# A change to a kernel

A Trainium2 kernel in raw Bass. Each change is traced through the code before it is run; then its result is given, and at the end why.

## The inputs

The reference program's inputs, by name, type and shape:

~~~text
x: float32 [8, 128, 16, 16]
L0_conv_Wq: float32 [128, 128]
L0_conv_bq: float32 [128]
L0_conv_Wk: float32 [128, 128]
L0_conv_bk: float32 [128]
L0_conv_Wv: float32 [128, 128]
L0_conv_bv: float32 [128]
L1_conv_w_in: float32 [256, 128]
L1_conv_b_in: float32 [256]
L1_conv_dw_w: float32 [224, 1, 7, 7]
L1_conv_dw_b: float32 [224]
L1_conv_pw0_w: float32 [64, 32]
L1_conv_pw0_b: float32 [64]
L1_conv_pw1_w: float32 [128, 64]
L1_conv_pw1_b: float32 [128]
L1_conv_w_out: float32 [128, 128]
L1_conv_b_out: float32 [128]
~~~

## The kernel

This version passes the check below. Parts that the changes do not touch are left out, as marked.

~~~python
from contextlib import ExitStack
import concourse.bass as bass
from concourse import mybir
F32 = mybir.dt.float32
ALU = mybir.AluOpType
ACT = mybir.ActivationFunctionType
AX_X = mybir.AxisListType.X
C = 128
B, H, W = 8, 16, 16
HW = H * W
S = 4
GN = 4
K = 7
PAD = K // 2
BW = B * W
CH = 512
NCH = 4
IPC = CH // HW
EPS = 1e-5
OFF_BLOCK = -1e30
POOL_CHUNKS = (0, 1, 2)
WARM = (0, 5, 3, 2, 4, 4)
WARM_START = 9
WARM_CONV = 4
PACKS_AFTER = 3
WARM_STATS = 6
DIMS = (C // 4, C // 2, C)
T = 2
CPT = C // (T * H)
SIDE = C // T
GCH = T * CPT
RCH = T * GCH
ROUNDS = [(s, n) for s in range(3) for n in range(DIMS[s] // RCH)]
NR = len(ROUNDS)
NG = NR * T
SETS = 2
TAP_ORDER = (3, 0, 1, 2, 4, 5, 6)
ROUNDS_OF = [[r for r, (s, _) in enumerate(ROUNDS) if s == st] for st in range(3)]
# ... lines 39 to 42 left out
POOL_BACK = 11
NARROW = 4
WIDE = NR - NARROW
SPREAD_PER_ROUND = 2
POOL_INPUTS = range(6)
X1_BY_PE = 3
DVE_INB = 2
HALF = C // 2
EARLY_DW2 = 4
EARLY = [("wq", C), ("wk", C), ("wv", C), ("wv_rows", C), ("ident", C), ("offmask", C),
         ("bq", 1), ("bk", 1), ("bv", 1), ("b_inA", 1), ("b_inB", 1), ("pw0_b", 1), ("pw1_b", 1),
         ("b_out", 1), ("eps", 1), ("own", CPT), ("dw_b", NG)]
LATE = [("w_in", 2 * C), ("pw0", DIMS[1]), ("pw1", C), ("w_outA", C), ("w_outB", C)]
def columns(layout):
    at, out = 0, {}
    for name, n in layout:
        out[name] = (at, at + n)
        at += n
    return out, at
E_COL, E_N = columns(EARLY)
L_COL, L_N = columns(LATE)
def in_place(n, j, i, c):
    return n * RCH + j + T * (CPT * i + c)
def out_place(n, i, j, c):
    return n * RCH + i + T * (CPT * j + c)
def build(nc, x, gavg, early, late, taps, narrow, out):
    with ExitStack() as ctx:
        def sb(name, shape, dt=F32):
            return ctx.enter_context(nc.sbuf_tensor(name, shape, dt))
        def sem(name):
            return ctx.enter_context(nc.semaphore(name))
        x_sb = sb("x_sb", [C, B, H, W])
        x1 = sb("x1", [C, B, H, W])
        x1n = sb("x1n", [C, B, HW])
        g_sb = sb("g_sb", [C, 2, C])
        e_sb = sb("e_sb", [C, E_N])
        l_sb = sb("l_sb", [C, L_N])
        toep = sb("toep", [C, NR, T, K, SIDE])
        tcol = sb("tcol", [C, NARROW, T, K, H])
        abcA = sb("abcA", [C, H, BW])
        abcB = sb("abcB", [C, H, BW])
# ... lines 84 to 91 left out
        hot = sb("hot", [C, C])
        st = sb("st", [C, B, 6])
        colsum = sb("colsum", [C, B, H, S])
        sums = sb("sums", [C, 2, B, H])
        pairs = sb("pairs", [C, len(POOL_CHUNKS) * IPC, HW // 2])
        dev2 = sb("dev2", [C, B, 2])
        within2 = sb("within2", [C, B, 2])
        rowsum2 = sb("rowsum2", [C, B, H // S, 2, S])
        std = sb("std", [C, B])
        warm = sb("warm", [C, 3])
# ... lines 102 to 119 left out
        msum = sb("msum", [C, B])
        m2 = sb("m2", [C, B])
# ... lines 122 to 130 left out
        std2 = sb("std2", [C, B])
        ocen = sb("ocen", [C, B, H])
        shift = sb("shift", [C, B, H])
        xo = sb("xo", [C, H, W])
        ob = sb("ob", [C, B, H])
        a2 = sb("a2", [C, B])
        bank = [ctx.enter_context(nc.psum_tensor(f"bank{i}", [C, CH], F32)) for i in range(8)]
        psM, psV, psD = bank[6], bank[7], bank[4]
        psQ, psK, psVt, psS = bank[0], bank[1], bank[2], bank[3]
        psP, psO = bank[4], bank[0]
        psWG, psVG = bank[5], bank[1]
        unread = bank[5]
        def ecol(name, rows=C):
            a, b = E_COL[name]
            return e_sb[0:rows, a:b]
        def lcol(name, rows=C):
            a, b = L_COL[name]
            return l_sb[0:rows, a:b]
        hot_done = sem("hot_done")
        x_in = [sem(f"x_in{b}") for b in range(B)]
        gavg_in, early_in, late_in = sem("gavg_in"), sem("early_in"), sem("late_in")
        taps_in = [sem(f"taps_in{r}") for r in range(WIDE)]
        narrow_in, spread_done = sem("narrow_in"), sem("spread_done")
        pairs_done, colsum_pool, colsum_dve = sem("pairs_done"), sem("colsum_pool"), sem("colsum_dve")
        dev_ps, within2_done = sem("dev_ps"), sem("within2_done")
        stats_done, mean_ps, dev2_done, var_ps = sem("stats_done"), sem("mean_ps"), sem("dev2_done"), sem("var_ps")
        rowsum_pool = sem("rowsum_pool")
        wvg_ps, wvg_done, vg_ps, vg_done = sem("wvg_ps"), sem("wvg_done"), sem("vg_ps"), sem("vg_done")
        nmax_done, pTsum_done, xsum_done = sem("nmax_done"), sem("pTsum_done"), sem("xsum_done")
        std_done, std2_done = sem("std_done"), sem("std2_done")
# ... lines 161 to 164 left out
        mean2_ps, within_done, yq_done, var2_ps = sem("mean2_ps"), sem("within_done"), sem("yq_done"), sem("var2_ps")
        xrow_done, yrow_done = sem("xrow_done"), sem("yrow_done")
        vbias_done = sem("vbias_done")
        x1n_done = sem("x1n_done")
        inA_ps, inB_ps, inA_act, inA_dve = sem("inA_ps"), sem("inB_ps"), sem("inA_act"), sem("inA_dve")
        inB_act, inB_dve = sem("inB_act"), sem("inB_dve")
        cin_in = [sem(f"cin_in{g}") for g in range(NG)]
        conv_ps, conv_act, conv_dve = sem("conv_ps"), sem("conv_act"), sem("conv_dve")
        dw_in = [sem(f"dw_in{r}") for r in range(NR)]
# ... lines 174 to 182 left out
        dve_step = sem("dve_step")
        def pair(t, k):
            return t[:, :, k * IPC * W:(k + 1) * IPC * W]
        def by_image(t, k):
            return pair(t, k).rearrange("p h (b w) -> p b h w", w=W)
        def image(t, b):
            return t[:, :, b * W:(b + 1) * W]
        def rows(t):
            return t.rearrange("p (b h w) -> p b h w", b=IPC, h=H)
        def both(t):
            return t.rearrange("p (h m) -> p h m", h=H)
        def quarter(k):
            return slice(k * DIMS[0], (k + 1) * DIMS[0])
        def half(k):
            return slice(k % 2 * HALF, (k % 2 + 1) * HALF)
        def pw_bank(k):
            return bank[4 + k]
        def out_bank(k):
            return bank[k]
        STEPS = [(0, 6), (1, 7), (4, 2), (5, 3)]
        POOL_H2 = (6, 7, 3)
        DVE_H2 = (0, 1, 2, 4, 5)
        def out_count(b):
            return [image for step in STEPS for image in step].index(b) + 1
        def conv_bank(r, i):
            return bank[r % SETS * T + i]
        ACT_BANKS, DVE_BANKS = range(T // 2), range(T // 2, T)
        PER = T // 2
        def source(r, j):
            s, n = ROUNDS[r]
            tile, first = ((abcA, DIMS[0]), (abcA, 2 * DIMS[0]), (abcB, 0))[s]
            at = first + in_place(n, j, 0, 0)
            return tile[at:at + T * (GCH - 1) + 1:T]
        def target(r, i):
            s, n = ROUNDS[r]
            at = out_place(n, i, 0, 0)
            return dw[s][at:at + T * (GCH - 1) + 1:T]
        def wait_evicted(eng, r, i):
            if i in ACT_BANKS:
                eng.wait_ge(conv_act, r * PER + i + 1)
            else:
                eng.wait_ge(conv_dve, r * PER + i - PER + 1)
        def send_back(eng, r, i, done):
            wait_evicted(eng, r, i)
            eng.dma_start(target(r, i), cout[:, r * T + i, :]).then_inc(done, 16)
        def wait_back(eng, rounds):
            for r in rounds:
                if r < POOL_BACK:
                    eng.wait_ge(dw_in_pool[r], 16 * T)
                elif r < NR - 1:
                    eng.wait_ge(dw_in[r], 16 * T)
                else:
                    eng.wait_ge(dw_in[r], 16 * PER)
                    eng.wait_ge(dw_in_act, 16 * PER)
        def by_pool(r, j):
            return r in POOL_INPUTS and j == 1
        def send_in(eng, r, j, done):
            eng.dma_start(cin[:, r * T + j, :], source(r, j)).then_inc(done, 16)
        def wait_inA(eng):
            eng.wait_ge(inA_act, NCH)
            eng.wait_ge(inA_dve, 1)
        def wait_inB(eng):
            eng.wait_ge(inB_dve, DVE_INB)
            eng.wait_ge(inB_act, NCH - DVE_INB)
        def conv_bias(r, i):
            at = E_COL["dw_b"][0] + r * T + i
            return e_sb[:, at:at + 1]
        def load_image(eng, b):
            eng.dma_start(x_sb[:, b].rearrange("c h w -> c (h w)"), x[b].rearrange("c h w -> c (h w)")
                          ).then_inc(x_in[b], 16)
        def wait_pair(eng, k):
            for b in range(k * IPC, (k + 1) * IPC):
                eng.wait_ge(x_in[b], 16)
        def store(eng, lo, hi, done):
            eng.dma_start(out[lo:hi].rearrange("b c h w -> c b (h w)"),
                          x1[:, lo:hi].rearrange("c b h w -> c b (h w)")).then_inc(done, 16)
        block = ctx.enter_context(nc.Block())
        @block.sync
        def _(sp):
            for b in range(0, B, 2):
                load_image(sp, b)
            sp.wait_ge(x_in[PACKS_AFTER], 16)
            sp.dma_start(e_sb[:, :], early).then_inc(early_in, 16)
            sp.dma_start(l_sb[:, :], late).then_inc(late_in, 16)
            for r in range(WIDE):
                sp.dma_start(toep[:, r], taps[:, r]).then_inc(taps_in[r], 16)
            sp.dma_start(tcol[:, :, :, :, :], narrow).then_inc(narrow_in, 16)
            for r in range(NR):
                if r == 0:
                    wait_inA(sp)
                elif r == ROUNDS_OF[2][0]:
                    wait_inB(sp)
                for j in range(T):
                    if not by_pool(r, j):
                        send_in(sp, r, j, cin_in[r * T + j])
            for r in range(POOL_BACK, NR - 1):
                for i in range(T):
                    send_back(sp, r, i, dw_in[r])
            for i in DVE_BANKS:
                send_back(sp, NR - 1, i, dw_in[NR - 1])
            sp.wait_ge(y_done[0], 1)
            store(sp, 0, 2, stored)
            sp.wait_ge(y_done[1], 1)
            store(sp, 6, 8, stored)
            sp.wait_ge(y_done[1], 2)
            store(sp, 4, 6, stored)
            sp.wait_ge(stored, 16 * 3)
        @block.gpsimd
        def _(pool):
            for n, k in enumerate(POOL_CHUNKS):
                im, half = slice(k * IPC, (k + 1) * IPC), slice(n * IPC, (n + 1) * IPC)
                wait_pair(pool, k)
                xs = x_sb[:, im].rearrange("p b h w -> p (b h w)").rearrange("p (n s) -> p n s", s=2)
                nc.gpsimd.tensor_tensor(pairs[:, half], xs[:, :, 0], xs[:, :, 1], ALU.add).then_inc(pairs_done, 1)
                pool.wait_ge(pairs_done, n + 1)
                ps = pairs[:, half].rearrange("p b n -> p (b n)").rearrange("p (n s) -> p n s", s=2)
                nc.gpsimd.tensor_tensor(colsum[:, im].rearrange("p b h v -> p (b h v)"), ps[:, :, 0], ps[:, :, 1],
                                        ALU.add).then_inc(colsum_pool, 1)
            def row_sums(lo, hi):
                cs = colsum[:, lo:hi].rearrange("p b (u t s) v -> p (b u) t (s v)", t=2, s=S // 2)
                rs = rowsum2[:, lo:hi].rearrange("p b u s v -> p (b u) s v")
                nc.gpsimd.tensor_tensor(rs.rearrange("p n s v -> p n (s v)"), cs[:, :, 0], cs[:, :, 1], ALU.add
                                        ).then_inc(rowsum_pool, 1)
                pool.wait_ge(rowsum_pool, 1 if lo == 0 else 3)
                nc.gpsimd.tensor_tensor(sums[:, 0, lo:hi].rearrange("p b (u v) -> p (b u) v", v=S), rs[:, :, 0], rs[:, :, 1],
                                        ALU.add).then_inc(rowsum_pool, 1)
            pool.wait_ge(colsum_pool, len(POOL_CHUNKS))
            row_sums(0, len(POOL_CHUNKS) * IPC)
            pool.wait_ge(colsum_dve, 1)
            row_sums(len(POOL_CHUNKS) * IPC, B)
            for r in POOL_INPUTS:
                if r == POOL_INPUTS[0]:
                    wait_inA(pool)
                send_in(pool, r, 1, cin_in[r * T + 1])
            for r in range(POOL_BACK):
                for i in range(T):
                    send_back(pool, r, i, dw_in_pool[r])
            pool.wait_ge(p1_done, NCH)
            wait_back(pool, ROUNDS_OF[2][EARLY_DW2:])
            for n, b in enumerate(POOL_H2):
                k = b // IPC
                if n:
                    pool.wait_ge(h2b_pool, n)
                nc.gpsimd.tensor_tensor(h2b[HALF:C, k // 2, b % IPC], image(p1[HALF:C, k], b % IPC), image(dw[2][HALF:C], b),
                                        ALU.mult).then_inc(h2b_pool, 1)
        @block.scalar
        def _(act):
            for b in range(1, B, 2):
                load_image(act, b)
            act.dma_start(g_sb[:, :, :], gavg).then_inc(gavg_in, 16)
            act.wait_ge(gavg_in, 16)
            nc.scalar.activation(warm[:, 0:1], g_sb[:, 0, 0:1], ACT.Sqrt)
            act.wait_ge(dev_ps, 1)
            nc.scalar.activation(dev2[:, :, :].rearrange("p b s -> p (b s)"), psD[:, 0:2 * B], ACT.Square,
                                 scale=float(HW // 32)).then_inc(dev2_done, 1)
            act.wait_ge(early_in, 16)
            act.wait_ge(var_ps, 1)
            nc.scalar.activation(std[:, :], psV[:, 0:B], ACT.Sqrt, bias=ecol("eps"), scale=4.0 / HW).then_inc(std_done, 1)
            nc.scalar.activation(warm[:, 1:2], g_sb[:, 0, 0:1], ACT.Exp)
            act.wait_ge(qk_ps, 1)
            nc.scalar.activation(q_sb[:, :], psQ[:, 0:C], ACT.Identity, bias=ecol("bq")).then_inc(q_done, 1)
            act.wait_ge(wvg_ps, 1)
            nc.scalar.copy(wvg_sb[:, :], psWG[:, 0:C]).then_inc(wvg_done, 1)
            act.wait_ge(nmax_done, 1)
            nc.scalar.activation(probs[:, :], psS[:, 0:C], ACT.Exp, bias=nmax[:, :], accum_out=rsum[:, :]
                                 ).then_inc(exp_done, 1)
            act.wait_ge(v_ps, 1)
            nc.scalar.copy(v_sb[:, :], psVt[:, 0:C]).then_inc(v_done, 1)
            act.wait_ge(vg_ps, 1)
            nc.scalar.activation(vg_sb[:, :], psVG[:, 0:C], ACT.Copy, scale=float(W)).then_inc(vg_done, 1)
            nc.scalar.activation(warm[:, 2:3], g_sb[:, 0, 0:1], ACT.Sqrt)
            act.wait_ge(vbias_done, 1)
            act.wait_ge(yrow_done, 1)
            nc.scalar.activation(o_sb[:, :, :].rearrange("p b h -> p (b h)"), psO[:, 0:C], ACT.Identity,
                                 bias=vbias[:, 0:1], scale=float(W)).then_inc(o_done, 1)
            act.wait_ge(var2_ps, 1)
            nc.scalar.activation(std2[:, :], psV[:, 0:B], ACT.Sqrt, bias=ecol("eps"), scale=8.0 / (GN * HW)
                                 ).then_inc(std2_done, 1)
            for k in range(NCH - 1):
                act.wait_ge(inA_ps, k + 1)
                nc.scalar.activation(by_image(abcA, k), rows(bank[k][:, :]), ACT.Identity, bias=ecol("b_inA")
                                     ).then_inc(inA_act, 1)
            act.wait_ge(inA_ps, NCH + 1)
            nc.scalar.activation(image(abcA, B - 1), rows(bank[2 * NCH - 1][:, :])[:, 0], ACT.Identity,
                                 bias=ecol("b_inA")).then_inc(inA_act, 1)
            for k in range(DVE_INB, NCH):
                act.wait_ge(inB_ps, k + 1)
                nc.scalar.activation(by_image(abcB, k), rows(bank[4 + k][:, :]), ACT.Identity, bias=ecol("b_inB")
                                     ).then_inc(inB_act, 1)
            def first_product(k):
                act.wait_ge(pw1_ps, k + 1)
                nc.scalar.activation(p1[:, k].rearrange("p h m -> p (h m)"), pw_bank(k)[:, :], ACT.Identity,
                                     bias=ecol("pw1_b")).then_inc(p1_done, 1)
            def spread(n):
                r, c = n // CPT, n % CPT
                nc.scalar.activation(
                    toep[:, WIDE + r].rearrange("p j k s -> p (j k) s")[:, :, c * H:(c + 1) * H],
                    tcol[:, r].rearrange("p j k o -> p (j k) o"), ACT.Copy,
                    scale=e_sb[:, E_COL["own"][0] + c:E_COL["own"][0] + c + 1]).then_inc(spread_done, 1)
            act.wait_ge(narrow_in, 16)
            for r in range(NR):
                for i in ACT_BANKS:
                    act.wait_ge(conv_ps, r * T + i + 1)
                    nc.scalar.activation(cout[:, r * T + i, :], conv_bank(r, i)[:, 0:BW], ACT.Identity,
                                         bias=conv_bias(r, i)).then_inc(conv_act, 1)
                for n in range(r * SPREAD_PER_ROUND, min((r + 1) * SPREAD_PER_ROUND, NARROW * CPT)):
                    spread(n)
# ... lines 390 to 404 left out
        def _(dve):
            steps = [0]
            def mark(ins):
                steps[0] += 1
                ins.then_inc(dve_step, 1)
                return steps[0]
            def link(ins):
                dve.wait_ge(dve_step, mark(ins))
            nc.vector.memset(hot[:, :], 1.0).then_inc(hot_done, 1)
            for b in range(B):
                dve.wait_ge(x_in[b], 16)
                nc.vector.bn_stats(st[:, b, :], x_sb[:, b, :, :].rearrange("p h w -> p (h w)")).then_inc(stats_done, 1)
            def column_sums(k):
                im = slice(k * IPC, (k + 1) * IPC)
                return nc.vector.tensor_reduce(
                    colsum[:, im], x_sb[:, im].rearrange("p b h (v s) -> p b h v s", s=S), AX_X, ALU.add)
            column_sums(3).then_inc(colsum_dve, 1)
            dve.wait_ge(stats_done, B)
            nc.vector.tensor_scalar(within2[:, :, :], st[:, :, 2:6:3], 0.5, None, ALU.mult).then_inc(within2_done, 1)
            dve.wait_ge(mean_ps, 1)
            dve.wait_ge(rowsum_pool, 4)
            def centre(half):
                return nc.vector.scalar_tensor_tensor(
                    centred[:, half, :, :], sums[:, half, :, :], 1.0 / H,
                    psM[:, 0:B].unsqueeze(2).to_broadcast([C, B, H]), ALU.mult, ALU.subtract)
            def normalise(half):
                nc.vector.tensor_tensor(normed[:, half, :, :], centred[:, half, :, :],
                                        a1[:, :].unsqueeze(2).to_broadcast([C, B, H]), ALU.mult
                                        ).then_inc(normed_done, 1)
            link(centre(0))
            dve.wait_ge(std_done, 1)
            link(nc.vector.reciprocal(a1[:, :], std[:, :]))
            normalise(0)
            dve.wait_ge(colsum_dve, 1)
            link(nc.vector.tensor_reduce(sums[:, 1, :, :], colsum[:, :, :, :], AX_X, ALU.add))
            nc.vector.tensor_tensor(mdiff[:, :], st[:, :, 1], st[:, :, 4], ALU.subtract)
            nc.vector.tensor_tensor(msum[:, :], st[:, :, 1], st[:, :, 4], ALU.add)
            nc.vector.tensor_tensor(m2[:, :], st[:, :, 2], st[:, :, 5], ALU.add)
            dve.wait_ge(early_in, 16)
            for n, times in enumerate((W, W * H, 4 * W)):
                nc.vector.tensor_scalar(vbias[:, n:n + 1], ecol("bv"), float(times), None, ALU.mult).then_inc(vbias_done, 1)
            dve.wait_ge(qk_ps, 2)
            nc.vector.tensor_scalar(k_sb[:, :], psK[:, 0:C], ecol("bk"), float(C) ** -0.5, ALU.add, ALU.mult
# ... lines 448 to 452 left out
            dve.wait_ge(score_ps, 1)
            nc.vector.tensor_reduce(nmax[:, :], psS[:, 0:C], AX_X, ALU.max, negate=True).then_inc(nmax_done, 1)
            normalise(1)
            nc.vector.tensor_scalar(xsum[:, :], msum[:, :], HW / 2.0 / W, vbias[:, 1:2], ALU.mult, ALU.add
# ... lines 457 to 473 left out
            nc.vector.scalar_tensor_tensor(
                yrow[:, :, :].rearrange("p b h -> p (b h)"), psO[:, 0:C], 4.0 * W,
                xrow[:, :, :].rearrange("p b h -> p (b h)"), ALU.mult, ALU.add).then_inc(yrow_done, 1)
            dve.wait_ge(dve_step, rsq_there)
            within_there = mark(nc.vector.scalar_tensor_tensor(within[:, :], rsq[:, :], -1.0 / W, m2[:, :],
                                                               ALU.mult, ALU.add))
            dve.wait_ge(yrow_done, 1)
            dve.wait_ge(mean2_ps, 1)
            yd_there = mark(nc.vector.scalar_tensor_tensor(
                yd[:, :, :], psM[:, 0:B].unsqueeze(2).to_broadcast([C, B, H]), -32.0 / (GN * H), yrow[:, :, :],
                ALU.mult, ALU.add))
            dve.wait_ge(dve_step, within_there)
            nc.vector.tensor_scalar(within[:, :], within[:, :], 0.0, None, ALU.max).then_inc(within_done, 1)
            dve.wait_ge(dve_step, yd_there)
            link(nc.vector.tensor_tensor(yd2[:, :, :], yd[:, :, :], yd[:, :, :], ALU.mult))
            nc.vector.tensor_reduce(yq[:, :], yd2[:, :, :], AX_X, ALU.add).then_inc(yq_done, 1)
            dve.wait_ge(o_done, 1)
            link(nc.vector.scalar_tensor_tensor(
                ocen[:, :, :], psM[:, 0:B].unsqueeze(2).to_broadcast([C, B, H]), -8.0 / (GN * H), o_sb[:, :, :],
                ALU.mult, ALU.add))
            xo_there = mark(nc.vector.tensor_tensor(xo[:, :, :], x_sb[:, 0], ocen[:, 0, :].unsqueeze(2).to_broadcast([C, H, W]),
                                                    ALU.add))
            dve.wait_ge(std2_done, 1)
            link(nc.vector.reciprocal(a2[:, :], std2[:, :]))
            dve.wait_ge(dve_step, xo_there)
            nc.vector.tensor_scalar(x1n[:, 0, :], xo[:, :, :].rearrange("p h w -> p (h w)"), a2[:, 0:1], None, ALU.mult
                                    ).then_inc(x1n_done, 1)
            link(nc.vector.tensor_tensor(shift[:, :, :], ocen[:, :, :], a2[:, :].unsqueeze(2).to_broadcast([C, B, H]),
                                         ALU.mult))
            for b in range(1, B):
                nc.vector.scalar_tensor_tensor(
                    x1n[:, b, :].rearrange("p (h w) -> p h w", h=H), x_sb[:, b], a2[:, b:b + 1],
                    shift[:, b, :].unsqueeze(2).to_broadcast([C, H, W]), ALU.mult, ALU.add).then_inc(x1n_done, 1)
            dve.wait_ge(inA_ps, NCH)
            nc.vector.tensor_scalar(image(abcA, B - IPC), rows(bank[NCH - 1][:, :])[:, 0], ecol("b_inA"), None, ALU.add
                                    ).then_inc(inA_dve, 1)
            for k in range(DVE_INB):
                dve.wait_ge(inB_ps, k + 1)
                nc.vector.tensor_scalar(by_image(abcB, k), rows(bank[4 + k][:, :]), ecol("b_inB"), None, ALU.add
                                        ).then_inc(inB_dve, 1)
            link(nc.vector.tensor_scalar(ob[:, :, :], o_sb[:, :, :], ecol("b_out"), None, ALU.add))
            def bias_residual(k):
                im = slice(k * IPC, (k + 1) * IPC)
                nc.vector.tensor_tensor(
                    x1[:, im].rearrange("p b h w -> p (b h) w"), x_sb[:, im].rearrange("p b h w -> p (b h) w"),
                    ob[:, im].rearrange("p b h -> p (b h)").unsqueeze(2).to_broadcast([C, IPC * H, W]),
                    ALU.add).then_inc(x1_biased, 1)
            def evict(r):
                for i in DVE_BANKS:
                    dve.wait_ge(conv_ps, r * T + i + 1)
                    nc.vector.tensor_scalar(cout[:, r * T + i, :], conv_bank(r, i)[:, 0:BW], conv_bias(r, i), None,
                                            ALU.add).then_inc(conv_dve, 1)
            def make_h0(k):
                nc.vector.tensor_tensor(h0[quarter(k)], pair(abcA[0:DIMS[0]], k), pair(dw[0][0:DIMS[0]], k),
                                        ALU.mult).then_inc(h0_done, 1)
            def make_h1(k):
                dve.wait_ge(pw0_ps, k + 1)
                nc.vector.scalar_tensor_tensor(
                    h1[half(k), k // 2], both(pw_bank(k)[0:DIMS[1], :]), ecol("pw0_b", DIMS[1]),
                    pair(dw[1][0:DIMS[1]], k), ALU.add, ALU.mult).then_inc(h1_done, 1)
# ... lines 534 to 566 left out
        def _(pe):
            mm = nc.tensor.matmul
            gavg, less_own = g_sb[:, 0, :], g_sb[:, 1, :]
            def keep_warm(n, to=unread):
                for _ in range(n):
                    mm(to[:, 0:C], hot[:, :], hot[:, :], start=True, stop=True)
            pe.wait_ge(hot_done, 1)
            keep_warm(WARM_START)
            for b in range(WARM_STATS):
                pe.wait_ge(stats_done, b + 1)
                keep_warm(1)
            pe.wait_ge(gavg_in, 16)
            pe.wait_ge(stats_done, B)
            mm(psD[:, 0:2 * B], less_own, st[:, :, 1:6:3], start=True, stop=False)
            mm(psD[:, 0:2 * B], gavg, st[:, :, 4:0:-3], start=False, stop=True).then_inc(dev_ps, 1)
            mm(psM[:, 0:B], gavg, st[:, :, 1], start=True, stop=False)
            mm(psM[:, 0:B], gavg, st[:, :, 4], start=False, stop=True).then_inc(mean_ps, 1)
            pe.wait_ge(within2_done, 1)
            mm(psV[:, 0:B], gavg, within2[:, :, 0], start=True, stop=False)
            mm(psV[:, 0:B], gavg, within2[:, :, 1], start=False, stop=False)
            keep_warm(WARM[0])
            pe.wait_ge(dev2_done, 1)
            mm(psV[:, 0:B], gavg, dev2[:, :, 0], start=False, stop=False)
            mm(psV[:, 0:B], gavg, dev2[:, :, 1], start=False, stop=True).then_inc(var_ps, 1)
            keep_warm(WARM[1])
            pe.wait_ge(early_in, 16)
            mm(psS[:, 0:C], ecol("ident"), ecol("offmask"), start=True, stop=False)
            pe.wait_ge(normed_done, 1)
            mm(psQ[:, 0:C], ecol("wq"), normed[:, 0, :, :], start=True, stop=True).then_inc(qk_ps, 1)
            mm(psK[:, 0:C], ecol("wk"), normed[:, 0, :, :], start=True, stop=True).then_inc(qk_ps, 1)
            mm(psWG[:, 0:C], ecol("wv_rows"), gavg, start=True, stop=True).then_inc(wvg_ps, 1)
            pe.wait_ge(q_done, 1)
            keep_warm(1, psQ)
            pe.wait_ge(k_done, 1)
            mm(psS[:, 0:C], q_sb[:, :], k_sb[:, :], start=False, stop=True).then_inc(score_ps, 1)
            pe.wait_ge(wvg_done, 1)
            keep_warm(WARM[2])
# ... lines 604 to 611 left out
            pe.wait_ge(pT_done, 1)
            mm(psO[:, 0:C], v_sb[:, :], pT[:, :, :], start=True, stop=True).then_inc(o_ps, 1)
            pe.wait_ge(xsum_done, 1)
            mm(psM[:, 0:B], gavg, xsum[:, :], start=True, stop=False)
            pe.wait_ge(vg_done, 1)
            pe.wait_ge(pTsum_done, 1)
            mm(psM[:, 0:B], vg_sb[:, :], pTsum[:, :], start=False, stop=True).then_inc(mean2_ps, 1)
            keep_warm(WARM[4])
            pe.wait_ge(within_done, 1)
            mm(psV[:, 0:B], gavg, within[:, :], start=True, stop=False)
            pe.wait_ge(yq_done, 1)
            mm(psV[:, 0:B], gavg, yq[:, :], start=False, stop=True).then_inc(var2_ps, 1)
            keep_warm(WARM[5])
            pe.wait_ge(late_in, 16)
            for b in range(IPC):
                pe.wait_ge(x1n_done, b + 1)
                ins = mm(bank[0][:, b * HW:(b + 1) * HW], lcol("w_in")[:, 0:C], x1n[:, b, :], start=True, stop=True)
            ins.then_inc(inA_ps, 1)
            for k in range(1, NCH - 1):
                pe.wait_ge(x1n_done, (k + 1) * IPC)
                mm(bank[k][:, :], lcol("w_in")[:, 0:C], x1n[:, k * IPC:(k + 1) * IPC, :], start=True, stop=True
                   ).then_inc(inA_ps, 1)
            for b in range(B - IPC, B):
                pe.wait_ge(x1n_done, b + 1)
                mm(bank[NCH - 1 + NCH * (b == B - 1)][:, 0:HW], lcol("w_in")[:, 0:C], x1n[:, b, :],
                   start=True, stop=True).then_inc(inA_ps, 1)
            for k in range(NCH):
                if k == NCH - 1:
                    pe.wait_ge(inA_act, NCH)
                mm(bank[4 + k][:, :], lcol("w_in")[:, C:2 * C], x1n[:, k * IPC:(k + 1) * IPC, :],
                   start=True, stop=True).then_inc(inB_ps, 1)
            wait_inA(pe)
            keep_warm(WARM_CONV, bank[2])
            for r in range(NR):
                if r < WIDE:
                    pe.wait_ge(taps_in[r], 16)
                else:
                    pe.wait_ge(spread_done, (r - WIDE + 1) * CPT)
                for j in range(T):
                    pe.wait_ge(cin_in[r * T + j], 16)
# ... lines 652 to 698 left out
def kernel(**inputs):
# ... lines 700 to 708 left out
    early = np.zeros((C, E_N), np.float32)
    late = np.zeros((C, L_N), np.float32)
    def put(pack, cols, name, block):
        lo, hi = cols[name]
        pack[:block.shape[0], lo:lo + block.shape[1]] = block
# ... lines 714 to 731 left out
    w_in, b_in = L1["w_in"][in_order], L1["b_in"][in_order]
# ... lines 733 to 735 left out
    pw0_w, pw1_w = np.tile(pw0_w, (1, 4)), np.tile(pw1_w, (1, 2))
    w_outA, w_outB = np.tile(w_out[:, :HALF], (1, 2)), np.tile(w_out[:, HALF:], (1, 2))
    gavg = np.where(same_group, np.float32(1 / 8), np.float32(0))
    gpack = np.stack([gavg, gavg - np.eye(C, dtype=np.float32)], axis=1)
    put(early, E_COL, "eps", np.full((C, 1), EPS, np.float32))
    put(early, E_COL, "own", (p[:, None] // H % CPT == np.arange(CPT)[None, :]).astype(np.float32))
    put(early, E_COL, "ident", np.eye(C, dtype=np.float32))
    put(early, E_COL, "offmask", np.where(same_image, np.float32(0), np.float32(OFF_BLOCK)))
# ... lines 744 to 752 left out
    args = [nc.dram_tensor(f"in_{n}", v.shape, F32, kind="ExternalInput").ap() for n, v in arrays.items()]
    out = nc.dram_tensor("out_0", (B, C, H, W), F32, kind="ExternalOutput").ap()
# ... lines 755 to 758 left out
~~~

## The check

Each version is built for the chip and then run in the instruction-level simulator with its race detector on. The run must end, and the outputs must be finite and agree with the reference within bounds. A version can fail by a data race, a semaphore race, a deadlock, NaN or inf, wrong values, a read of memory that it has not written, or a refusal by the build. The simulator fills memory that was never written with NaN and refuses most reads of bytes that still belong to an earlier tile.

## Change 1, to the kernel above

~~~diff
--- before.py
+++ after.py
@@ -46,12 +46,11 @@
 SPREAD_PER_ROUND = 2
 POOL_INPUTS = range(6)
 X1_BY_PE = 3
-DVE_INB = 2
 HALF = C // 2
 EARLY_DW2 = 4
 EARLY = [("wq", C), ("wk", C), ("wv", C), ("wv_rows", C), ("ident", C), ("offmask", C),
          ("bq", 1), ("bk", 1), ("bv", 1), ("b_inA", 1), ("b_inB", 1), ("pw0_b", 1), ("pw1_b", 1),
-         ("b_out", 1), ("eps", 1), ("own", CPT), ("dw_b", NG)]
+         ("b_out", 1), ("own", CPT), ("dw_b", NG)]
 LATE = [("w_in", 2 * C), ("pw0", DIMS[1]), ("pw1", C), ("w_outA", C), ("w_outB", C)]
 def columns(layout):
     at, out = 0, {}
@@ -73,7 +72,9 @@
             return ctx.enter_context(nc.semaphore(name))
         x_sb = sb("x_sb", [C, B, H, W])
         x1 = sb("x1", [C, B, H, W])
-        x1n = sb("x1n", [C, B, HW])
+        w_scaled = sb("w_scaled", [C, B, 2 * C])
+        half_g = sb("half_g", [C, C])
+        eps = sb("eps", [C, 1])
         g_sb = sb("g_sb", [C, 2, C])
         e_sb = sb("e_sb", [C, E_N])
         l_sb = sb("l_sb", [C, L_N])
@@ -95,7 +96,6 @@
         sums = sb("sums", [C, 2, B, H])
         pairs = sb("pairs", [C, len(POOL_CHUNKS) * IPC, HW // 2])
         dev2 = sb("dev2", [C, B, 2])
-        within2 = sb("within2", [C, B, 2])
         rowsum2 = sb("rowsum2", [C, B, H // S, 2, S])
         std = sb("std", [C, B])
         warm = sb("warm", [C, 3])
@@ -131,7 +131,7 @@
         std2 = sb("std2", [C, B])
         ocen = sb("ocen", [C, B, H])
         shift = sb("shift", [C, B, H])
-        xo = sb("xo", [C, H, W])
+        shifted = sb("shifted", [C, 2, B, H])
         ob = sb("ob", [C, B, H])
         a2 = sb("a2", [C, B])
         bank = [ctx.enter_context(nc.psum_tensor(f"bank{i}", [C, CH], F32)) for i in range(8)]
@@ -139,6 +139,7 @@
         psQ, psK, psVt, psS = bank[0], bank[1], bank[2], bank[3]
         psP, psO = bank[4], bank[0]
         psWG, psVG = bank[5], bank[1]
+        psShift = bank[6]
         unread = bank[5]
         def ecol(name, rows=C):
             a, b = E_COL[name]
@@ -152,7 +153,8 @@
         taps_in = [sem(f"taps_in{r}") for r in range(WIDE)]
         narrow_in, spread_done = sem("narrow_in"), sem("spread_done")
         pairs_done, colsum_pool, colsum_dve = sem("pairs_done"), sem("colsum_pool"), sem("colsum_dve")
-        dev_ps, within2_done = sem("dev_ps"), sem("within2_done")
+        dev_ps, half_done, eps_done = sem("dev_ps"), sem("half_done"), sem("eps_done")
+        m2_done, msum_done = sem("m2_done"), sem("msum_done")
         stats_done, mean_ps, dev2_done, var_ps = sem("stats_done"), sem("mean_ps"), sem("dev2_done"), sem("var_ps")
         rowsum_pool = sem("rowsum_pool")
         wvg_ps, wvg_done, vg_ps, vg_done = sem("wvg_ps"), sem("wvg_done"), sem("vg_ps"), sem("vg_done")
@@ -165,9 +167,9 @@
         mean2_ps, within_done, yq_done, var2_ps = sem("mean2_ps"), sem("within_done"), sem("yq_done"), sem("var2_ps")
         xrow_done, yrow_done = sem("xrow_done"), sem("yrow_done")
         vbias_done = sem("vbias_done")
-        x1n_done = sem("x1n_done")
-        inA_ps, inB_ps, inA_act, inA_dve = sem("inA_ps"), sem("inB_ps"), sem("inA_act"), sem("inA_dve")
-        inB_act, inB_dve = sem("inB_act"), sem("inB_dve")
+        a2_done, first_scaled, wA_done, wB_done = sem("a2_done"), sem("first_scaled"), sem("wA_done"), sem("wB_done")
+        shift_done, shift_ps, shifted_done = sem("shift_done"), sem("shift_ps"), sem("shifted_done")
+        inA_ps, inB_ps, inA_dve, inB_dve = sem("inA_ps"), sem("inB_ps"), sem("inA_dve"), sem("inB_dve")
         cin_in = [sem(f"cin_in{g}") for g in range(NG)]
         conv_ps, conv_act, conv_dve = sem("conv_ps"), sem("conv_act"), sem("conv_dve")
         dw_in = [sem(f"dw_in{r}") for r in range(NR)]
@@ -239,11 +241,9 @@
         def send_in(eng, r, j, done):
             eng.dma_start(cin[:, r * T + j, :], source(r, j)).then_inc(done, 16)
         def wait_inA(eng):
-            eng.wait_ge(inA_act, NCH)
-            eng.wait_ge(inA_dve, 1)
+            eng.wait_ge(inA_dve, NCH - 1 + IPC)
         def wait_inB(eng):
-            eng.wait_ge(inB_dve, DVE_INB)
-            eng.wait_ge(inB_act, NCH - DVE_INB)
+            eng.wait_ge(inB_dve, NCH)
         def conv_bias(r, i):
             at = E_COL["dw_b"][0] + r * T + i
             return e_sb[:, at:at + 1]
@@ -289,6 +289,7 @@
             sp.wait_ge(stored, 16 * 3)
         @block.gpsimd
         def _(pool):
+            nc.gpsimd.memset(eps[:, :], EPS).then_inc(eps_done, 1)
             for n, k in enumerate(POOL_CHUNKS):
                 im, half = slice(k * IPC, (k + 1) * IPC), slice(n * IPC, (n + 1) * IPC)
                 wait_pair(pool, k)
@@ -298,18 +299,15 @@
                 ps = pairs[:, half].rearrange("p b n -> p (b n)").rearrange("p (n s) -> p n s", s=2)
                 nc.gpsimd.tensor_tensor(colsum[:, im].rearrange("p b h v -> p (b h v)"), ps[:, :, 0], ps[:, :, 1],
                                         ALU.add).then_inc(colsum_pool, 1)
-            def row_sums(lo, hi):
-                cs = colsum[:, lo:hi].rearrange("p b (u t s) v -> p (b u) t (s v)", t=2, s=S // 2)
-                rs = rowsum2[:, lo:hi].rearrange("p b u s v -> p (b u) s v")
-                nc.gpsimd.tensor_tensor(rs.rearrange("p n s v -> p n (s v)"), cs[:, :, 0], cs[:, :, 1], ALU.add
-                                        ).then_inc(rowsum_pool, 1)
-                pool.wait_ge(rowsum_pool, 1 if lo == 0 else 3)
-                nc.gpsimd.tensor_tensor(sums[:, 0, lo:hi].rearrange("p b (u v) -> p (b u) v", v=S), rs[:, :, 0], rs[:, :, 1],
-                                        ALU.add).then_inc(rowsum_pool, 1)
+            own = slice(0, len(POOL_CHUNKS) * IPC)
             pool.wait_ge(colsum_pool, len(POOL_CHUNKS))
-            row_sums(0, len(POOL_CHUNKS) * IPC)
-            pool.wait_ge(colsum_dve, 1)
-            row_sums(len(POOL_CHUNKS) * IPC, B)
+            cs = colsum[:, own].rearrange("p b (u t s) v -> p (b u) t (s v)", t=2, s=S // 2)
+            rs = rowsum2[:, own].rearrange("p b u s v -> p (b u) s v")
+            nc.gpsimd.tensor_tensor(rs.rearrange("p n s v -> p n (s v)"), cs[:, :, 0], cs[:, :, 1], ALU.add
+                                    ).then_inc(rowsum_pool, 1)
+            pool.wait_ge(rowsum_pool, 1)
+            nc.gpsimd.tensor_tensor(sums[:, 0, own].rearrange("p b (u v) -> p (b u) v", v=S), rs[:, :, 0], rs[:, :, 1],
+                                    ALU.add).then_inc(rowsum_pool, 1)
             for r in POOL_INPUTS:
                 if r == POOL_INPUTS[0]:
                     wait_inA(pool)
@@ -330,15 +328,18 @@
             for b in range(1, B, 2):
                 load_image(act, b)
             act.dma_start(g_sb[:, :, :], gavg).then_inc(gavg_in, 16)
+            act.wait_ge(hot_done, 1)
+            nc.scalar.activation(warm[:, 0:1], hot[:, 0:1], ACT.Sqrt)
             act.wait_ge(gavg_in, 16)
-            nc.scalar.activation(warm[:, 0:1], g_sb[:, 0, 0:1], ACT.Sqrt)
+            nc.scalar.activation(half_g[:, :], g_sb[:, 0, :], ACT.Copy, scale=0.5).then_inc(half_done, 1)
             act.wait_ge(dev_ps, 1)
             nc.scalar.activation(dev2[:, :, :].rearrange("p b s -> p (b s)"), psD[:, 0:2 * B], ACT.Square,
                                  scale=float(HW // 32)).then_inc(dev2_done, 1)
+            act.wait_ge(eps_done, 1)
+            act.wait_ge(var_ps, 1)
+            nc.scalar.activation(std[:, :], psV[:, 0:B], ACT.Sqrt, bias=eps[:, :], scale=4.0 / HW).then_inc(std_done, 1)
+            nc.scalar.activation(warm[:, 1:2], g_sb[:, 0, 0:1], ACT.Exp)
             act.wait_ge(early_in, 16)
-            act.wait_ge(var_ps, 1)
-            nc.scalar.activation(std[:, :], psV[:, 0:B], ACT.Sqrt, bias=ecol("eps"), scale=4.0 / HW).then_inc(std_done, 1)
-            nc.scalar.activation(warm[:, 1:2], g_sb[:, 0, 0:1], ACT.Exp)
             act.wait_ge(qk_ps, 1)
             nc.scalar.activation(q_sb[:, :], psQ[:, 0:C], ACT.Identity, bias=ecol("bq")).then_inc(q_done, 1)
             act.wait_ge(wvg_ps, 1)
@@ -356,19 +357,16 @@
             nc.scalar.activation(o_sb[:, :, :].rearrange("p b h -> p (b h)"), psO[:, 0:C], ACT.Identity,
                                  bias=vbias[:, 0:1], scale=float(W)).then_inc(o_done, 1)
             act.wait_ge(var2_ps, 1)
-            nc.scalar.activation(std2[:, :], psV[:, 0:B], ACT.Sqrt, bias=ecol("eps"), scale=8.0 / (GN * HW)
+            nc.scalar.activation(std2[:, :], psV[:, 0:B], ACT.Sqrt, bias=eps[:, :], scale=8.0 / (GN * HW)
                                  ).then_inc(std2_done, 1)
-            for k in range(NCH - 1):
-                act.wait_ge(inA_ps, k + 1)
-                nc.scalar.activation(by_image(abcA, k), rows(bank[k][:, :]), ACT.Identity, bias=ecol("b_inA")
-                                     ).then_inc(inA_act, 1)
-            act.wait_ge(inA_ps, NCH + 1)
-            nc.scalar.activation(image(abcA, B - 1), rows(bank[2 * NCH - 1][:, :])[:, 0], ACT.Identity,
-                                 bias=ecol("b_inA")).then_inc(inA_act, 1)
-            for k in range(DVE_INB, NCH):
-                act.wait_ge(inB_ps, k + 1)
-                nc.scalar.activation(by_image(abcB, k), rows(bank[4 + k][:, :]), ACT.Identity, bias=ecol("b_inB")
-                                     ).then_inc(inB_act, 1)
+            act.wait_ge(late_in, 16)
+            act.wait_ge(a2_done, 1)
+            for b in range(1, B):
+                nc.scalar.activation(w_scaled[:, b, 0:C], lcol("w_in")[:, 0:C], ACT.Copy, scale=a2[:, b:b + 1]
+                                     ).then_inc(wA_done, 1)
+            for b in range(B):
+                nc.scalar.activation(w_scaled[:, b, C:2 * C], lcol("w_in")[:, C:2 * C], ACT.Copy, scale=a2[:, b:b + 1]
+                                     ).then_inc(wB_done, 1)
             def first_product(k):
                 act.wait_ge(pw1_ps, k + 1)
                 nc.scalar.activation(p1[:, k].rearrange("p h m -> p (h m)"), pw_bank(k)[:, :], ACT.Identity,
@@ -418,11 +416,17 @@
                 im = slice(k * IPC, (k + 1) * IPC)
                 return nc.vector.tensor_reduce(
                     colsum[:, im], x_sb[:, im].rearrange("p b h (v s) -> p b h v s", s=S), AX_X, ALU.add)
+            dve.wait_ge(stats_done, B)
+            nc.vector.tensor_tensor(m2[:, :], st[:, :, 2], st[:, :, 5], ALU.add).then_inc(m2_done, 1)
+            nc.vector.tensor_tensor(msum[:, :], st[:, :, 1], st[:, :, 4], ALU.add).then_inc(msum_done, 1)
             column_sums(3).then_inc(colsum_dve, 1)
-            dve.wait_ge(stats_done, B)
-            nc.vector.tensor_scalar(within2[:, :, :], st[:, :, 2:6:3], 0.5, None, ALU.mult).then_inc(within2_done, 1)
+            last = slice(len(POOL_CHUNKS) * IPC, B)
+            dve.wait_ge(colsum_dve, 1)
+            link(nc.vector.tensor_reduce(
+                sums[:, 0, last].rearrange("p b (u v) -> p (b u) v", v=S),
+                colsum[:, last].rearrange("p b (u s) v -> p (b u) v s", s=S), AX_X, ALU.add))
             dve.wait_ge(mean_ps, 1)
-            dve.wait_ge(rowsum_pool, 4)
+            dve.wait_ge(rowsum_pool, 2)
             def centre(half):
                 return nc.vector.scalar_tensor_tensor(
                     centred[:, half, :, :], sums[:, half, :, :], 1.0 / H,
@@ -435,11 +439,8 @@
             dve.wait_ge(std_done, 1)
             link(nc.vector.reciprocal(a1[:, :], std[:, :]))
             normalise(0)
-            dve.wait_ge(colsum_dve, 1)
             link(nc.vector.tensor_reduce(sums[:, 1, :, :], colsum[:, :, :, :], AX_X, ALU.add))
             nc.vector.tensor_tensor(mdiff[:, :], st[:, :, 1], st[:, :, 4], ALU.subtract)
-            nc.vector.tensor_tensor(msum[:, :], st[:, :, 1], st[:, :, 4], ALU.add)
-            nc.vector.tensor_tensor(m2[:, :], st[:, :, 2], st[:, :, 5], ALU.add)
             dve.wait_ge(early_in, 16)
             for n, times in enumerate((W, W * H, 4 * W)):
                 nc.vector.tensor_scalar(vbias[:, n:n + 1], ecol("bv"), float(times), None, ALU.mult).then_inc(vbias_done, 1)
@@ -488,29 +489,37 @@
             link(nc.vector.tensor_tensor(yd2[:, :, :], yd[:, :, :], yd[:, :, :], ALU.mult))
             nc.vector.tensor_reduce(yq[:, :], yd2[:, :, :], AX_X, ALU.add).then_inc(yq_done, 1)
             dve.wait_ge(o_done, 1)
-            link(nc.vector.scalar_tensor_tensor(
+            ocen_there = mark(nc.vector.scalar_tensor_tensor(
                 ocen[:, :, :], psM[:, 0:B].unsqueeze(2).to_broadcast([C, B, H]), -8.0 / (GN * H), o_sb[:, :, :],
                 ALU.mult, ALU.add))
-            xo_there = mark(nc.vector.tensor_tensor(xo[:, :, :], x_sb[:, 0], ocen[:, 0, :].unsqueeze(2).to_broadcast([C, H, W]),
-                                                    ALU.add))
+            dve.wait_ge(late_in, 16)
             dve.wait_ge(std2_done, 1)
-            link(nc.vector.reciprocal(a2[:, :], std2[:, :]))
-            dve.wait_ge(dve_step, xo_there)
-            nc.vector.tensor_scalar(x1n[:, 0, :], xo[:, :, :].rearrange("p h w -> p (h w)"), a2[:, 0:1], None, ALU.mult
-                                    ).then_inc(x1n_done, 1)
-            link(nc.vector.tensor_tensor(shift[:, :, :], ocen[:, :, :], a2[:, :].unsqueeze(2).to_broadcast([C, B, H]),
-                                         ALU.mult))
-            for b in range(1, B):
-                nc.vector.scalar_tensor_tensor(
-                    x1n[:, b, :].rearrange("p (h w) -> p h w", h=H), x_sb[:, b], a2[:, b:b + 1],
-                    shift[:, b, :].unsqueeze(2).to_broadcast([C, H, W]), ALU.mult, ALU.add).then_inc(x1n_done, 1)
-            dve.wait_ge(inA_ps, NCH)
-            nc.vector.tensor_scalar(image(abcA, B - IPC), rows(bank[NCH - 1][:, :])[:, 0], ecol("b_inA"), None, ALU.add
-                                    ).then_inc(inA_dve, 1)
-            for k in range(DVE_INB):
-                dve.wait_ge(inB_ps, k + 1)
-                nc.vector.tensor_scalar(by_image(abcB, k), rows(bank[4 + k][:, :]), ecol("b_inB"), None, ALU.add
-                                        ).then_inc(inB_dve, 1)
+            nc.vector.reciprocal(a2[:, :], std2[:, :]).then_inc(a2_done, 1)
+            dve.wait_ge(a2_done, 1)
+            nc.vector.tensor_scalar(w_scaled[:, 0, 0:C], lcol("w_in")[:, 0:C], a2[:, 0:1], None, ALU.mult
+                                    ).then_inc(first_scaled, 1)
+            dve.wait_ge(dve_step, ocen_there)
+            nc.vector.tensor_tensor(shift[:, :, :], ocen[:, :, :], a2[:, :].unsqueeze(2).to_broadcast([C, B, H]),
+                                    ALU.mult).then_inc(shift_done, 1)
+            for n, name in enumerate(("b_inA", "b_inB")):
+                dve.wait_ge(shift_ps, n + 1)
+                nc.vector.tensor_scalar(shifted[:, n, :, :].rearrange("p b h -> p (b h)"), psShift[:, n * C:(n + 1) * C],
+                                        ecol(name), None, ALU.add).then_inc(shifted_done, 1)
+            def add_shift(tile, product, n, lo, hi, done):
+                nc.vector.tensor_tensor(
+                    tile[:, :, lo * W:hi * W].rearrange("p h (b w) -> p b h w", w=W),
+                    product.rearrange("p (b h w) -> p b h w", h=H, w=W),
+                    shifted[:, n, lo:hi].unsqueeze(3).to_broadcast([C, hi - lo, H, W]), ALU.add).then_inc(done, 1)
+            dve.wait_ge(shifted_done, 2)
+            for k in range(NCH - 1):
+                dve.wait_ge(inA_ps, (k + 1) * IPC)
+                add_shift(abcA, bank[k][:, :], 0, k * IPC, (k + 1) * IPC, inA_dve)
+            for b in range(B - IPC, B):
+                dve.wait_ge(inA_ps, b + 1)
+                add_shift(abcA, bank[NCH - 1 + NCH * (b == B - 1)][:, 0:HW], 0, b, b + 1, inA_dve)
+            for k in range(NCH):
+                dve.wait_ge(inB_ps, (k + 1) * IPC)
+                add_shift(abcB, bank[4 + k][:, :], 1, k * IPC, (k + 1) * IPC, inB_dve)
             link(nc.vector.tensor_scalar(ob[:, :, :], o_sb[:, :, :], ecol("b_out"), None, ALU.add))
             def bias_residual(k):
                 im = slice(k * IPC, (k + 1) * IPC)
@@ -579,11 +588,11 @@
             pe.wait_ge(stats_done, B)
             mm(psD[:, 0:2 * B], less_own, st[:, :, 1:6:3], start=True, stop=False)
             mm(psD[:, 0:2 * B], gavg, st[:, :, 4:0:-3], start=False, stop=True).then_inc(dev_ps, 1)
-            mm(psM[:, 0:B], gavg, st[:, :, 1], start=True, stop=False)
-            mm(psM[:, 0:B], gavg, st[:, :, 4], start=False, stop=True).then_inc(mean_ps, 1)
-            pe.wait_ge(within2_done, 1)
-            mm(psV[:, 0:B], gavg, within2[:, :, 0], start=True, stop=False)
-            mm(psV[:, 0:B], gavg, within2[:, :, 1], start=False, stop=False)
+            pe.wait_ge(half_done, 1)
+            pe.wait_ge(m2_done, 1)
+            mm(psV[:, 0:B], half_g[:, :], m2[:, :], start=True, stop=False)
+            pe.wait_ge(msum_done, 1)
+            mm(psM[:, 0:B], half_g[:, :], msum[:, :], start=True, stop=True).then_inc(mean_ps, 1)
             keep_warm(WARM[0])
             pe.wait_ge(dev2_done, 1)
             mm(psV[:, 0:B], gavg, dev2[:, :, 0], start=False, stop=False)
@@ -623,23 +632,27 @@
             mm(psV[:, 0:B], gavg, yq[:, :], start=False, stop=True).then_inc(var2_ps, 1)
             keep_warm(WARM[5])
             pe.wait_ge(late_in, 16)
-            for b in range(IPC):
-                pe.wait_ge(x1n_done, b + 1)
-                ins = mm(bank[0][:, b * HW:(b + 1) * HW], lcol("w_in")[:, 0:C], x1n[:, b, :], start=True, stop=True)
-            ins.then_inc(inA_ps, 1)
-            for k in range(1, NCH - 1):
-                pe.wait_ge(x1n_done, (k + 1) * IPC)
-                mm(bank[k][:, :], lcol("w_in")[:, 0:C], x1n[:, k * IPC:(k + 1) * IPC, :], start=True, stop=True
+            for b in range(B):
+                if b == 0:
+                    pe.wait_ge(first_scaled, 1)
+                else:
+                    pe.wait_ge(wA_done, b)
+                to = bank[2 * NCH - 1][:, 0:HW] if b == B - 1 else bank[b // IPC][:, b % IPC * HW:(b % IPC + 1) * HW]
+                mm(to, w_scaled[:, b, 0:C], x_sb[:, b].rearrange("p h w -> p (h w)"), start=True, stop=True
                    ).then_inc(inA_ps, 1)
-            for b in range(B - IPC, B):
-                pe.wait_ge(x1n_done, b + 1)
-                mm(bank[NCH - 1 + NCH * (b == B - 1)][:, 0:HW], lcol("w_in")[:, 0:C], x1n[:, b, :],
-                   start=True, stop=True).then_inc(inA_ps, 1)
-            for k in range(NCH):
-                if k == NCH - 1:
-                    pe.wait_ge(inA_act, NCH)
-                mm(bank[4 + k][:, :], lcol("w_in")[:, C:2 * C], x1n[:, k * IPC:(k + 1) * IPC, :],
-                   start=True, stop=True).then_inc(inB_ps, 1)
+                if b == IPC - 1:
+                    pe.wait_ge(shift_done, 1)
+                    for n in range(2):
+                        mm(psShift[:, n * C:(n + 1) * C], lcol("w_in")[:, n * C:(n + 1) * C],
+                           shift[:, :, :].rearrange("p b h -> p (b h)"), start=True, stop=True).then_inc(shift_ps, 1)
+            for b in range(B):
+                pe.wait_ge(wB_done, b + 1)
+                if b == B - IPC:
+                    wait_inA(pe)
+                elif b == IPC * (NCH - 2):
+                    pe.wait_ge(shifted_done, 2)
+                mm(bank[4 + b // IPC][:, b % IPC * HW:(b % IPC + 1) * HW], w_scaled[:, b, C:2 * C],
+                   x_sb[:, b].rearrange("p h w -> p (h w)"), start=True, stop=True).then_inc(inB_ps, 1)
             wait_inA(pe)
             keep_warm(WARM_CONV, bank[2])
             for r in range(NR):
@@ -737,7 +750,6 @@
     w_outA, w_outB = np.tile(w_out[:, :HALF], (1, 2)), np.tile(w_out[:, HALF:], (1, 2))
     gavg = np.where(same_group, np.float32(1 / 8), np.float32(0))
     gpack = np.stack([gavg, gavg - np.eye(C, dtype=np.float32)], axis=1)
-    put(early, E_COL, "eps", np.full((C, 1), EPS, np.float32))
     put(early, E_COL, "own", (p[:, None] // H % CPT == np.arange(CPT)[None, :]).astype(np.float32))
     put(early, E_COL, "ident", np.eye(C, dtype=np.float32))
     put(early, E_COL, "offmask", np.where(same_image, np.float32(0), np.float32(OFF_BLOCK)))
~~~

### Trace

1. The diff in order.
- Constants: `DVE_INB` goes; `eps` leaves `EARLY`, so `E_N` shrinks by 1.
- Buffers: `x1n`, `within2`, `xo` go; `w_scaled`, `half_g`, `eps`, `shifted` arrive; `psShift = bank[6]`, the bank of `psM`.
- - Semaphores: `half_done`, `eps_done`, `m2_done`, `msum_done`, `a2_done`, `first_scaled`, `wA_done`, `wB_done`, `shift_done`, `shift_ps`, `shifted_done` are new; `within2_done`, `x1n_done`, `inA_act`, `inB_act` go.
- `wait_inA` becomes `inA_dve >= 5`, `wait_inB` becomes `inB_dve >= 4`.
- GpSimd: memset of `eps`; row sums for images 0-5 only.
- ScalarE: warm-up from `hot`, `half_g`, eps bias, scaled weights.
- VectorE: early `m2`, `msum`; row sums of images 6-7; `a2`, `shift`, `shifted`, all evictions.
- TensorE: statistics through `half_g`; one product per image with scaled weights; two shift products.

2. `eps` and `hot`. GpSimd runs `nc.gpsimd.memset(eps[:, :], EPS).then_inc(eps_done, 1)`, and ScalarE waits `eps_done` before the first Sqrt that reads it. The second Sqrt is later in the same program. The `hot` read follows `act.wait_ge(hot_done, 1)`. `ecol("eps")` is gone from both uses and the `put` is removed with the column. These close.

3. Row sums. GpSimd now covers images 0-5 and reaches `rowsum_pool` 2; VectorE waits 2. For images 6-7 the reduction reads `colsum[:, last]` after `colsum_dve >= 1`. The view `p b u v s` sums h = 4u..4u+3 for each v, as the GpSimd pair of adds does. Is the output shape a fault? Output is `[128, 8, 4]`, input before reduction `[128, 2, 4, 4, 4]`: 32 results both ways in the same order. Whether the builder insists on equal ranks is not shown. The later `sums[:, 1]` reduction reads all of `colsum`; `rowsum_pool >= 2` follows `colsum_pool >= 3`, so its former wait on `colsum_dve` is covered.

4. Statistics arithmetic. The old `within2` gave `gavg` times 0.5 times (M2 even + M2 odd); `half_g` times `m2` is equal. The old mean was `gavg*st1 + gavg*st4`, that is `gavg*msum`. The new line is `mm(psM[:, 0:B], half_g[:, :], msum[:, :], start=True, stop=True)`, which is half of that. With `gavg` 1/8 and `4.0 / HW` implying 4 channels per group, `gavg*msum` is the group mean, so `psM` now holds half the mean. `centre` still subtracts `psM` from `sums * 1/H`, a plain row mean. No printed line restores the factor 2. The shifted `normed` reaches q and k, and other paths through omitted lines; its size at the output depends on the data's group means, which may be small. This is a value fault of unknown magnitude.

5. Scaled weights. `a2` is written with `a2_done`; VectorE waits 1 and writes `w_scaled[:, 0, 0:C]` with `first_scaled`. ScalarE waits `late_in` and `a2_done`, then writes images 1..7 (`wA_done` 1..7) and second halves 0..7 (`wB_done` 1..8). TensorE waits `first_scaled` at b=0, `wA_done >= 1` at b=1, `>= 7` at b=7; `wB_done >= b + 1` afterwards. Every half is written before its product. `x_sb` was seen through `stats_done` by TensorE.

6. Counts. `inA_ps` goes to 8. VectorE waits 2, 4, 6 for banks 0-2, then 7 and 8 for banks 3 and 7: `inA_dve` ends at 3 + 2 = 5, as `wait_inA` asks. `inB_ps` waits are 2, 4, 6, 8, giving `inB_dve` 4. At inB b=6 TensorE waits `inA_dve >= 5`, so bank 7's inA data is evicted first. No deadlock: inA needs only the scaled weights and, after b=1, `shift_done`, which VectorE reaches before it waits on `inA_ps`.

7. Bank sharing during evictions. Bank 0 receives b=0 and b=1, and VectorE starts only at `inA_ps >= 2`; banks 1 and 2 likewise. Image 6 sits in bank 3 and image 7 in bank 7, so reading image 6 does not meet the write of image 7. inB evictions also wait for both images. These close by the full-bank counts.

8. Bank 6. Does old `psM` reading overlap the shift products? `ocen` is the last reader, and `dve.wait_ge(dve_step, ocen_there)` precedes `shift`, whose `shift_done` TensorE awaits. That closes. At inB b=4, `pe.wait_ge(shifted_done, 2)` protects the `shifted` reads.

9. Within the shift itself, TensorE issues n=0 into `psShift[:, 0:C]` and n=1 into `psShift[:, C:2 * C]` with no wait between, each adding 1 to `shift_ps`. VectorE at n=0 runs `dve.wait_ge(shift_ps, n + 1)`, so it starts at value 1 and reads columns 0-127 of bank 6. The n=1 product writes columns 128-255 of that bank, in all four quadrants. What orders them? The read follows product 0 only; product 1 waits on nothing from VectorE. The columns are disjoint, but the Trainium skill's PSUM page says a TensorE write and a VectorE access in one bank and quadrant collide even at disjoint columns, and that semaphores must guard by bank. One bank is 2 KiB, 512 fp32, so columns 0-255 are certainly one bank. Nothing closes this.

10. Is overlap likely? Product 1 is issued right behind product 0, and the read is released by product 0's completion. The read and the second write therefore fall in the same short window. The unchanged code separates such accesses, for example `act.wait_ge(yrow_done, 1)` before ScalarE reads `psO`, which VectorE reads too.

11. Weighing. Two faults stand: the unordered bank-6 read against the second shift product, which the synchronization leaves open, and the halved mean, whose effect appears only when outputs are compared. The bank conflict is met during the run, before that comparison. The rank mismatch of step 3 is a minor doubt. The forecast is a data race by PSUM bank conflict, with wrong values as the alternative if disjoint columns are not flagged.

Verdict before the run: it fails with a data race (chance of passing: 6 in 100).

### Result

The version failed with a data race.

~~~text
PsumBankConflict: PSUM bank conflict (core 0): DVE READ(bank6) and the earlier PE WRITE(bank6) both use PSUM bank 6, partitions 0-31, and nothing orders them: the earlier instruction is PE instruction #58 and engine DVE is only synchronized with PE instructions through #57.
Prior Instruction I-591 :  PE Matmult out=[dt.float32@bank6_set+128:[[512, 128], [1, 128]]] in=[dt.float32@shift_set:[[128, 128], [1, 128]], dt.float32@l_sb_set+128:[[704, 128], [1, 128]]] start_tensor_calc=True stop_tensor_calc=True tile_size=(128, 128) tile_position=(0, 0)  update:S[shift_ps]++1
Current Instruction I-399 : DVE TensorScalarPtr wait:S[shift_ps]>=1 out=[dt.float32@shifted_set:[[256, 128], [1, 128]]] in=[dt.float32@bank6_set:[[512, 128], [1, 128]], dt.float32@e_sb_set+771:[[808, 128], [1, 1]]] op0=AluOpType.add reverse0=False op1=AluOpType.bypass reverse1=False apply_transpose=False is_tensor_scalar_addr=False is_scalar_tensor_tensor=False is_tensor_tensor_scan=False negate_second_output=False  update:S[shifted_done]++1
~~~

## Trying a fix

Step 9 found it: `bank6` is `psShift`, DVE I-399 waits `shift_ps` 1, PE #57 is the first shift product, and unordered #58 (I-591) is the second. The read must await both. Step 4's halved mean needs `gavg` with `msum` and is mended too.

~~~diff
--- before.py
+++ after.py
@@ -503,5 +503,5 @@
                                     ALU.mult).then_inc(shift_done, 1)
             for n, name in enumerate(("b_inA", "b_inB")):
-                dve.wait_ge(shift_ps, n + 1)
+                dve.wait_ge(shift_ps, 2)
                 nc.vector.tensor_scalar(shifted[:, n, :, :].rearrange("p b h -> p (b h)"), psShift[:, n * C:(n + 1) * C],
                                         ecol(name), None, ALU.add).then_inc(shifted_done, 1)
@@ -593,5 +593,5 @@
             mm(psV[:, 0:B], half_g[:, :], m2[:, :], start=True, stop=False)
             pe.wait_ge(msum_done, 1)
-            mm(psM[:, 0:B], half_g[:, :], msum[:, :], start=True, stop=True).then_inc(mean_ps, 1)
+            mm(psM[:, 0:B], gavg, msum[:, :], start=True, stop=True).then_inc(mean_ps, 1)
             keep_warm(WARM[0])
             pe.wait_ge(dev2_done, 1)
~~~

TensorE issues both shift products without waiting on `shifted_done`, so `shift_ps` reaches 2 and no deadlock arises. Both DVE reads then follow both writes, and the next write to bank 6 already waits `shifted_done` 2. `gavg` times `msum` restores the former group mean, and `gavg_in` is already awaited. The remaining risk is a second conflict in left-out lines or a value difference in the scaled-weight path; neither shows in the printed lines. Chance of passing: 88 in 100.

The patched version passed the check.

The run confirms that the build and the check accept both hunks together; it was not run on a chip. Raising the wait to 2 cures the fault. The overlap that it removes, of the first `shifted` read with the second shift product, is the conflict itself. Making TensorE wait for `shifted_done` 1 before its n=1 product would also order the pair. The `gavg` hunk follows from the arithmetic, but no run tested it alone.

## Why change 1 failed

The deciding rule is the Trainium skill's PSUM page: two engines in one bank and quadrant collide even at disjoint columns, and on a chip an overlap raises `PSUM_COLLISION` and mostly gives the reader wrong data. Before the change there were no shift products, and in the printed lines VectorE read `psM` in that bank only after `mean_ps` or `mean2_ps`, each raised by the last matmul of its group. The increments sit on the matmuls and fire at completion, so the repaired wait is a real order.

The trace in hindsight. The verdict's forecast was right, and step 9 decided it.

Two reasons in the trace are wrong, and neither touches the verdict. Step 3 says that `rowsum_pool >= 2` covers the former wait on `colsum_dve`; it covers only the `colsum` of images 0-5, and images 6-7 are covered by the new `dve.wait_ge(colsum_dve, 1)` ahead of the reduction into `sums[:, 0, last]`. Step 4 calls `sums * 1/H` a row mean, which holds for half 1 only; half 0 holds means of 4 by 4 blocks.

Step 4's second fault, the halved mean, was not compared with the reference in the failing run, which stopped at the conflict. The patched version removes it. What the halved mean alone would do to the outputs is not run, and step 4 partly rested on left-out consumers of `normed`. Step 3's doubt about ranks in the row-sum reduction is settled: the failing version got past the build, and the patched version keeps that line and passes.

To carry over. When a change packs several matmul outputs into one PSUM bank and another engine reads them piece by piece, check that every read is ordered against every write to the same bank and quadrants, not just against the write of the columns it reads. Either the read waits for the write, or the later write waits for the read.
